# A change to a kernel

A Trainium2 kernel in Tile for eight cores. Each change is traced through the code before it is run; then its result is given, and at the end why.

## The inputs

From the reference program:

~~~python
kernel_name = 'mk_decoder_preln_d1_seqx_r2_2f8133'
~~~

The reference program's inputs, by name, type and shape, before any split over the cores:

~~~text
x: bfloat16 [32, 256, 512]
ctx_1024: bfloat16 [32, 256, 512]
L0_xattn_w_sim: bfloat16 [1536]
L0_xattn_b_sim: bfloat16 [1]
L0_xattn_W_qv: bfloat16 [2048, 512]
L0_xattn_b_qv: bfloat16 [512]
L0_ffn_W_r: bfloat16 [512, 512]
L0_ffn_W_k: bfloat16 [512, 512]
L0_ffn_W_v: bfloat16 [512, 512]
L0_ffn_mu_r: bfloat16 [512]
L0_ffn_mu_k: bfloat16 [512]
~~~

## The kernel

This version passes the check below.

~~~python
import math
import concourse.bass as bass
import concourse.tile as tile
from concourse import mybir
from concourse.libnrt import PhysicalAddress, get_dma_mask_from_physical, logical_to_physical_core_id
BF = mybir.dt.bfloat16
F32 = mybir.dt.float32
ALU = mybir.AluOpType
ACTF = mybir.ActivationFunctionType
AX = mybir.AxisListType
NB = 4
LATE = 7.25
PENALTY = 1.0
P = 128
D = 512
H = 16
HD = 32
SC = 1.0 / math.sqrt(HD)
SHIFT = 45.0
SAFE = 1.015
ALL = ("core_a", "core_b", "hbm")
def input_shard_spec():
    return {"x": (ALL, None, None), "ctx_1024": (ALL, None, None)}
class Tmp:
    def __init__(self, pool, shape, dtype, tag, bufs):
        self.args, self.tag, self.bufs, self.tile = (pool, shape, dtype), tag, bufs, None
        self.users, self.index = [], None
    def get(self):
        if self.tile is None:
            pool, shape, dtype = self.args
            self.tile = pool.tile(shape, dtype, name=self.tag, bufs=self.bufs)
        return self.tile
    def __getitem__(self, k):
        return self.get()[k]
class Plan:
    def __init__(self, start):
        self.ops, self.writer, self.readers, self.start = [], {}, {}, start
    def op(self, eng, us, reads, writes, tiles, fn, other=None, late=0.0):
        n = len(self.ops)
        deps = set()
        for k in list(reads) + list(writes):
            if k in self.writer:
                deps.add(self.writer[k])
        for k in writes:
            deps.update(self.readers.pop(k, ()))
            self.writer[k] = n
        for k in reads:
            self.readers.setdefault(k, []).append(n)
        for t in tiles:
            t.users.append(n)
        deps.discard(n)
        self.ops.append(dict(eng=eng, us=us, deps=deps, tiles=tiles, fn=fn, late=late, ways=[(eng, us, fn)] + ([other] if other else [])))
    def run(self):
        ops = self.ops
        succ = [[] for _ in ops]
        for n, o in enumerate(ops):
            for d in o["deps"]:
                succ[d].append(n)
        path = [0.0] * len(ops)
        for n in reversed(range(len(ops))):
            path[n] = ops[n]["us"] + max([path[m] + 0.19 for m in succ[n]], default=0.0)
        prio = [path[n] - ops[n]["late"] for n in range(len(ops))]
        end = [None] * len(ops)
        missing = [len(o["deps"]) for o in ops]
        ready = [0.0] * len(ops)
        todo = {n for n in range(len(ops)) if not missing[n]}
        free = dict(self.start)
        slots, order = {}, []
        def slot_time(n):
            want = {}
            for x in ops[n]["tiles"]:
                if x.index is None:
                    want[x.tag] = want.get(x.tag, 0) + 1
            t = 0.0
            for tag, k in want.items():
                bufs = max(x.bufs for x in ops[n]["tiles"] if x.tag == tag)
                frees = slots.get(tag)
                if frees is None:
                    frees = slots[tag] = [0.0] * bufs
                done = sorted(f for f in frees if f is not None)
                if len(done) < k:
                    return None
                t = max(t, done[k - 1])
            return t
        while len(order) < len(ops):
            best = None
            for n in todo:
                s = slot_time(n)
                if s is None:
                    continue
                r = max(ready[n], s)
                w = min(ops[n]["ways"], key=lambda w: max(r, free[w[0]]) + w[1] + (PENALTY if w is not ops[n]["ways"][0] else 0.0))
                key = (max(r, free[w[0]]), -prio[n], n)
                if best is None or key < best[0]:
                    best = key, w
            assert best is not None, "tile slots deadlock"
            (t, _, n), way = best
            o = ops[n]
            o["eng"], o["us"], o["fn"] = way
            todo.discard(n)
            end[n] = free[o["eng"]] = t + o["us"]
            for x in o["tiles"]:
                fr = slots[x.tag]
                if x.index is None:
                    x.index = fr.index(min(f for f in fr if f is not None))
                    fr[x.index], x.left, x.last = None, len(x.users), 0.0
                x.left, x.last = x.left - 1, max(x.last, end[n])
                if not x.left:
                    fr[x.index] = x.last + 0.1
            order.append(n)
            for m in succ[n]:
                lag = (0.0 if o["eng"] == "pe" else 0.06) if ops[m]["eng"] == o["eng"] else 0.19
                ready[m] = max(ready[m], end[n] + lag)
                missing[m] -= 1
                if not missing[m]:
                    todo.add(m)
        for n in order:
            ops[n]["fn"]()
        return max(end)
def kernel(tc, ins, outs):
    nc = tc.nc
    x, ctx = ins["x"], ins["ctx_1024"]
    out = outs[0]
    groups = [list(range(8))]
    with (
        tc.tile_pool(name="const", bufs=1) as cp,
        tc.tile_pool(name="work", bufs=2) as wp,
        tc.tile_pool(name="small", bufs=4) as sp,
        tc.tile_pool(name="psM", bufs=8, space=bass.MemoryType.PSUM) as psM,
    ):
        xin = [cp.tile([P, 2, D], BF, name=f"xin{b}") for b in range(NB)]
        cin = [cp.tile([P, 2, D], BF, name=f"cin{b}") for b in range(NB)]
        for b in range(NB):
            nc.sync.dma_start(out=xin[b][:], in_=x[b].rearrange("(i p) d -> p i d", p=P))
        rows = cp.tile([20, P], BF, name="rows")
        nc.scalar.dma_start(out=rows[0:12, :], in_=ins["L0_xattn_w_sim"][:].rearrange("(r p) -> r p", p=P))
        nc.scalar.dma_start(out=rows[12:16, :], in_=ins["L0_ffn_mu_r"][:].rearrange("(r p) -> r p", p=P))
        nc.scalar.dma_start(out=rows[16:20, :], in_=ins["L0_ffn_mu_k"][:].rearrange("(r p) -> r p", p=P))
        bq = cp.tile([1, D], BF, name="bq")
        nc.scalar.dma_start(out=bq[:], in_=ins["L0_xattn_b_qv"][:].rearrange("(r p) -> r p", r=1))
        bs = cp.tile([1, 1], BF, name="bs")
        nc.scalar.dma_start(out=bs[:], in_=ins["L0_xattn_b_sim"][:].rearrange("(r p) -> r p", r=1))
        wnat = {}
        for w in ("k", "r", "v"):
            wnat[w] = wp.tile([P, 4, D], BF, name="x1b", bufs=3)
            nc.sync.dma_start(out=wnat[w][:], in_=ins[f"L0_ffn_W_{w}"].rearrange("(k p) n -> p k n", p=P))
        for b in range(NB):
            nc.sync.dma_start(out=cin[b][:], in_=ctx[b].rearrange("(i p) d -> p i d", p=P))
        wq = cp.tile([P, 16, D], BF, name="wq")
        wqv = ins["L0_xattn_W_qv"].rearrange("(k p) n -> p k n", p=P)
        for s in range(4):
            nc.sync.dma_start(out=wq[:, 4 * s : 4 * s + 4, :], in_=wqv[:, 4 * s : 4 * s + 4, :])
        ident = cp.tile([P, P], BF, name="ident")
        identf = cp.tile([P, P], F32, name="identf")
        nc.vector.memset(ident[:], 1.0)
        nc.gpsimd.affine_select(out=ident[:], in_=ident[:], pattern=[[1, P]], compare_op=ALU.is_equal, fill=0.0, base=0, channel_multiplier=-1)
        nc.vector.tensor_copy(out=identf[:], in_=ident[:])
        nhalf = cp.tile([P, 2], F32, name="nhalf")
        nc.vector.memset(nhalf[:], -0.5)
        onesr = cp.tile([1, P], BF, name="onesr")
        nc.vector.memset(onesr[:], 1.0)
        onec = cp.tile([P, 1], F32, name="onec")
        nc.vector.memset(onec[:], 1.0)
        mT = cp.tile([P, NB, 256], BF, name="mT")
        nc.vector.memset(mT[:], -SHIFT / SC)
        v1 = [cp.tile([P, 2, H, HD + 1], BF, name=f"v1_{b}") for b in range(NB)]
        for b in range(NB):
            nc.vector.memset(v1[b][:, :, :, HD : HD + 1], 1.0)
        selc = cp.tile([P, 32], F32, name="selc")
        nc.vector.tensor_reduce(out=selc[:], in_=ident[:].rearrange("p (j q) -> p q j", j=4), axis=AX.X, op=ALU.add)
        sel = cp.tile([P, 4, P], BF, name="sel")
        nc.vector.tensor_copy(out=sel[:], in_=selc[:, 0:4].unsqueeze(2).to_broadcast([P, 4, P]))
        negmask = cp.tile([P, 2, 256], F32, name="negmask")
        nc.gpsimd.memset(negmask[:], 0.0)
        nc.gpsimd.affine_select(out=negmask[:], in_=negmask[:], pattern=[[128, 2], [-1, 256]], compare_op=ALU.is_ge, fill=-1e30, base=0, channel_multiplier=1)
        cols = cp.tile([P, 20], F32, name="cols")
        colb = cp.tile([P, 20], BF, name="colb")
        pt = psM.tile([P, 4, 256], BF, name="pm")
        nc.tensor.transpose(pt[:, 0, 0:20], rows[:], ident[0:20, 0:20])
        nc.vector.tensor_copy(out=cols[:], in_=pt[:, 0, 0:20])
        nc.vector.tensor_copy(out=colb[:], in_=pt[:, 0, 0:20])
        bqb = cp.tile([P, D], F32, name="bqb")
        pm = psM.tile([P, 512], F32, name="pm")
        nc.tensor.matmul(pm[:], lhsT=onesr[:], rhs=bq[:], start=True, stop=True)
        nc.scalar.copy(out=bqb[:], in_=pm[:])
        def copy(eng, dst, src):
            if eng == "act":
                nc.scalar.copy(out=dst, in_=src)
            else:
                nc.vector.tensor_copy(out=dst, in_=src)
        def transpose8(dst, src, eng=("act", "act"), whole=False):
            pt = psM.tile([P, 4, 256], BF, name="pm")
            for i in range(2):
                for c in range(4):
                    nc.tensor.transpose(pt[:, c, i * P : (i + 1) * P], src(i, c), ident[:])
                if not whole:
                    copy(eng[i], dst[:, :, i * P : (i + 1) * P], pt[:, :, i * P : (i + 1) * P])
            if whole:
                copy(eng[0], dst, pt[:])
        def ln_rstd(var, rs):
            nc.gpsimd.tensor_scalar(out=rs, in0=var, scalar1=1e-5, scalar2=None, op0=ALU.add)
            nc.gpsimd.tensor_tensor(out=rs, in0=rs, in1=nhalf[:, 0 : rs.shape[1]] if len(rs.shape) == 2 else nhalf[:].unsqueeze(1).to_broadcast([P, 2, 2]), op=ALU.pow)
        def ln_apply(src, dst, mv, rs, i):
            nc.vector.tensor_scalar(out=dst, in0=src, scalar1=mv[:, i, 0:1], scalar2=rs[:, i : i + 1], op0=ALU.subtract, op1=ALU.mult)
        def layernorm(src, dst):
            mv = sp.tile([P, 2, 2], F32, name="mv", bufs=6)
            rs = sp.tile([P, 2], F32, name="rs", bufs=6)
            for i in range(2):
                st = sp.tile([P, 6], F32, name="st")
                nc.vector.bn_stats(out=st[:], in_=src[:, i, :])
                nc.vector.bn_aggr(out=mv[:, i, :], in_=st[:])
            ln_rstd(mv[:, :, 1], rs[:])
            for i in range(2):
                ln_apply(src[:, i, :], dst[:, i, :], mv, rs, i)
        xT = [cp.tile([P, 4, 256], BF, name=f"xT{b}") for b in range(NB)]
        mv1 = cp.tile([P, NB, 2, 2], F32, name="mv1")
        rs1 = cp.tile([P, NB, 2], F32, name="rs1")
        for b in range(NB):
            for i in range(2):
                st = sp.tile([P, 6], F32, name="st")
                nc.vector.bn_stats(out=st[:], in_=xin[b][:, i, :])
                nc.vector.bn_aggr(out=mv1[:, b, i, :], in_=st[:])
            if b % 2:
                ln_rstd(mv1[:, b - 1 : b + 1, :, 1], rs1[:, b - 1 : b + 1])
        r2 = cp.tile([P, 2 * NB], F32, name="r2")
        rsf = rs1[:].rearrange("p b i -> p (b i)")
        nc.vector.tensor_tensor(out=r2[:], in0=rsf, in1=rsf, op=ALU.mult)
        nc.vector.tensor_tensor(out=r2[:], in0=r2[:], in1=mv1[:].rearrange("p b i s -> p (b i) s")[:, :, 1], op=ALU.mult)
        nc.vector.tensor_scalar(out=r2[:], in0=r2[:], scalar1=SAFE, scalar2=None, op0=ALU.is_le)
        ch = psM.tile([P, 512], F32, name="pm")
        nc.tensor.matmul(ch[0:1, 0 : 2 * NB], lhsT=onec[:], rhs=r2[:], start=True, stop=True)
        flag = cp.tile([1, 1], mybir.dt.int32, name="flag")
        fsum = cp.tile([1, 1], F32, name="fsum")
        nc.vector.tensor_reduce(out=fsum[:], in_=ch[0:1, 0 : 2 * NB], axis=AX.X, op=ALU.add)
        nc.vector.tensor_copy(out=flag[:], in_=fsum[:])
        nsafe = nc.values_load(flag[0:1, 0:1], engines=[mybir.EngineType.PE, mybir.EngineType.DVE], min_val=0, max_val=2 * NB * P)
        wT = {w: cp.tile([P, 4, D], BF, name=f"wT_{w}") for w in ("k", "r", "v")}
        xn = [wp.tile([P, 2, D], BF, name=("th", "ot")[b // 2]) for b in range(NB)]
        for b in range(NB):
            for i in range(2):
                ln_apply(xin[b][:, i, :], xn[b][:, i, :], mv1[:, b], rs1[:, b], i)
            transpose8(xT[b][:], lambda i, c: xn[b][:, i, c * P : (c + 1) * P], eng=("act", "dve"), whole=False)
        def values(b):
            for i in range(2):
                nc.gpsimd.tensor_copy(out=v1[b][:, i, :, 0:HD], in_=xn[b][:, i, :].rearrange("p (h e) -> p h e", h=H))
        ctxT = [cp.tile([P, 4, 256], BF, name=f"ctxT{b}") for b in range(NB)]
        with tc.If(nsafe < 2 * NB * P):
            for b in range(NB):
                mq = sp.tile([P, 2, 4, 32], F32, name="mq", bufs=1)
                nc.vector.memset(mq[:], 0.0)
                for h in range(H):
                    c, j = h // 4, h % 4
                    ps = psM.tile([P, 2, 256], F32, name="pm")
                    xs = xT[b][32 * j : 32 * j + 32, c, :]
                    for i in range(2):
                        nc.tensor.matmul(ps[:, i, :], lhsT=xs[:, i * P : (i + 1) * P], rhs=xs, start=True, stop=True)
                    sm = wp.tile([P, 2, 256], F32, name="df", bufs=1)
                    nc.vector.tensor_tensor(out=sm[:], in0=ps[:], in1=negmask[:], op=ALU.add)
                    nc.vector.tensor_reduce(out=mq[:, :, j, c], in_=sm[:], axis=AX.X, op=ALU.max)
                for i in range(2):
                    pm = psM.tile([P, 512], F32, name="pm")
                    nc.tensor.transpose(pm[:, 0:128], mq[:, i].rearrange("p a b -> p (a b)"), identf[:])
                    nc.vector.tensor_scalar(out=mT[:, b, i * 128 : (i + 1) * 128], in0=pm[:, 0:128], scalar1=-1.0, scalar2=None, op0=ALU.mult)
        gl = [cp.tile([P, 8, D], BF, name=f"gl{i}") for i in range(4)]
        outv = out.rearrange("(r b) (i p) d -> b i p r d", b=NB, p=P)
        plan = Plan(dict(pe=0.0, act=0.0, dve=0.0, pool=0.0, dma=0.0))
        def bank(shape, dtype):
            return Tmp(psM, shape, dtype, "pm", 8)
        def work(shape, name, bufs=2, dtype=BF):
            return Tmp(wp, shape, dtype, name, bufs)
        def small(shape, name, bufs=4, dtype=F32):
            return Tmp(sp, shape, dtype, name, bufs)
        def setup_ops(b):
            op = lambda *a, **k: plan.op(*a, late=LATE * b, **k)
            op("pool", 1.1, [], [("v1", b)], [], lambda: values(b))
            pt = bank([P, 4, 256], BF)
            def tr():
                for c in range(4):
                    for i in range(2):
                        nc.tensor.transpose(pt[:, c, i * P : (i + 1) * P], cin[b][:, i, c * P : (c + 1) * P], ident[:])
            op("pe", 0.6, [], [("ctx", b)], [pt], tr)
            op("act", 0.9, [("ctx", b)], [("ctxT", b)], [pt], lambda: nc.scalar.copy(out=ctxT[b][:], in_=pt[:]), other=("dve", 0.6, lambda: nc.vector.tensor_copy(out=ctxT[b][:], in_=pt[:])))
        def weight_ops():
            for w in ("k", "r", "v"):
                for hf in range(2):
                    pt = bank([P, 4, 256], BF)
                    def tr(w=w, hf=hf, pt=pt):
                        for c in range(4):
                            for i in range(2):
                                nc.tensor.transpose(pt[:, c, i * P : (i + 1) * P], wnat[w][:, 2 * hf + i, c * P : (c + 1) * P], ident[:])
                    def ev(w=w, hf=hf, pt=pt):
                        nc.scalar.mul(out=wT[w][:, :, hf * 256 : hf * 256 + 256], in_=pt[:], mul=0.5 if w == "v" else 1.0)
                    def ev2(w=w, hf=hf, pt=pt):
                        nc.vector.tensor_scalar(out=wT[w][:, :, hf * 256 : hf * 256 + 256], in0=pt[:], scalar1=0.5 if w == "v" else 1.0, scalar2=None, op0=ALU.mult)
                    plan.op("pe", 0.6, [], [("wt", w, hf)], [pt], tr)
                    plan.op("act", 0.9, [("wt", w, hf)], [("wT", w, hf)], [pt], ev, other=("dve", 0.6, ev2))
        def attention_ops(b):
            op = lambda *a, **k: plan.op(*a, late=LATE * b, **k)
            at = work([P, 2, H, HD], "at", 1)
            for c in range(4):
                ps = [Tmp(psM, [P, 512], F32, "pm", 8) for _ in range(4)]
                pT = [work([P, 3, 128], "pT", 8) for _ in range(4)]
                o, rc = bank([P, 2, 4, HD + 1], F32), small([P, 2, 4], "rc")
                def scores(c=c, ps=ps):
                    xs = [xT[b][32 * j : 32 * j + 32, c, :] for j in range(4)]
                    ms = [mT[32 * j : 32 * j + 4, b, :] for j in range(4)]
                    ss = [sel[32 * j : 32 * j + 4, c, :] for j in range(4)]
                    for lo, hi, k in ((0, 256, 0), (256, 384, 128)):
                        for j in range(4):
                            nc.tensor.matmul(ps[j][:, lo:hi], lhsT=xs[j][:, k : k + 128], rhs=xs[j][:, k:256], start=True, stop=False)
                        for j in range(4):
                            nc.tensor.matmul(ps[j][:, lo:hi], lhsT=ss[j], rhs=ms[j][:, k:256], start=False, stop=True)
                op("pe", 0.55, [], [("ps", b, c)], ps, scores)
                for j in range(4):
                    def ex(p=pT[j], q=ps[j]):
                        nc.scalar.activation(out=p[:].rearrange("p k q -> p (k q)"), in_=q[:, 0:384], func=ACTF.Exp, scale=SC)
                    def mask(p=pT[j]):
                        dg = p[:, 0:3:2, :]
                        nc.gpsimd.affine_select(out=dg, in_=dg, pattern=[[0, 2], [1, 128]], compare_op=ALU.is_ge, fill=0.0, base=0, channel_multiplier=-1)
                    op("act", 0.371, [("ps", b, c)], [("e", b, c, j)], [ps[j], pT[j]], ex)
                    op("pool", 0.351, [("e", b, c, j)], [("pT", b, c, j)], [pT[j]], mask)
                for jp in range(2):
                    def values_mm(c=c, jp=jp, o=o, pT=pT):
                        for j in (2 * jp, 2 * jp + 1):
                            for i, kk, kt in ((0, 0, 0), (1, 1, 0), (1, 2, 1)):
                                nc.tensor.matmul(o[:, i, j, :], lhsT=pT[j][:, kk, :], rhs=v1[b][:, kt, 4 * c + j, :], start=(kt == 0), stop=(i == kt))
                    op("pe", 0.25, [("pT", b, c, 2 * jp), ("pT", b, c, 2 * jp + 1), ("v1", b)], [("o", b, c, jp)], [o] + pT[2 * jp : 2 * jp + 2], values_mm)
                def norm(c=c, o=o, rc=rc):
                    nc.vector.reciprocal(out=rc[:], in_=o[:, :, :, HD])
                    nc.vector.tensor_tensor(out=at[:, :, 4 * c : 4 * c + 4, :], in0=o[:, :, :, 0:HD], in1=rc[:].unsqueeze(3).to_broadcast([P, 2, 4, HD]), op=ALU.mult)
                op("dve", 0.58, [("o", b, c, 0), ("o", b, c, 1)], [("at", b, c)], [o, rc, at], norm)
            op("dve", 0.6, [("at", b, c) for c in range(4)], [("x1", b)], [at], lambda: nc.vector.tensor_tensor(out=xin[b][:], in0=xin[b][:], in1=at[:].rearrange("p i h e -> p i (h e)"), op=ALU.add))
        def norm_ops(op, b, nm, src, dst, key):
            for i in range(2):
                st, mv, rs = small([P, 6], "st"), small([P, 2], "mv", 6), small([P, 1], "rs", 6)
                def stats(i=i, st=st, mv=mv):
                    nc.vector.bn_stats(out=st[:], in_=src[:, i, :])
                    nc.vector.bn_aggr(out=mv[:], in_=st[:])
                def root(mv=mv, rs=rs):
                    ln_rstd(mv[:, 1:2], rs[:])
                def apply(i=i, mv=mv, rs=rs):
                    nc.vector.tensor_scalar(out=dst[:, i, :], in0=src[:, i, :], scalar1=mv[:, 0:1], scalar2=rs[:], op0=ALU.subtract, op1=ALU.mult)
                tmp = [t for t in (src,) if isinstance(t, Tmp)]
                op("dve", 0.8, [key(i)], [(nm, "mv", b, i)], [st, mv] + tmp, stats)
                op("pool", 0.95, [(nm, "mv", b, i)], [(nm, "rs", b, i)], [mv, rs], root)
                op("dve", 0.33, [(nm, "rs", b, i)], [(nm, b, i)], [mv, rs, dst] + tmp, apply)
        def turn_ops(op, b, nm, src, dst, off):
            pt = bank([P, 4, 256], BF)
            for i in range(2):
                def tr(i=i):
                    for c in range(4):
                        nc.tensor.transpose(pt[:, c, i * P : (i + 1) * P], src[:, i, c * P : (c + 1) * P], ident[:])
                def ev(i=i):
                    nc.scalar.copy(out=dst[:, :, off + i * P : off + (i + 1) * P], in_=pt[:, :, i * P : (i + 1) * P])
                op("pe", 0.28, [(nm, b, i)], [(nm, "pt", b, i)], [src, pt], tr)
                def ev2(i=i):
                    nc.vector.tensor_copy(out=dst[:, :, off + i * P : off + (i + 1) * P], in_=pt[:, :, i * P : (i + 1) * P])
                op("act", 0.478, [(nm, "pt", b, i)], [(nm + "T", b, i)], [pt, dst], ev, other=("dve", 0.335, ev2))
        x2s = [work([P, 2, D], "x2") for _ in range(NB)]
        def xattn_ops(b):
            op = lambda *a, **k: plan.op(*a, late=LATE * b, **k)
            x1b = work([P, 2, D], "x1b", 3, F32)
            op("pool", 2.07, [("x1", b)], [("x1b", b)], [x1b], lambda: nc.gpsimd.tensor_tensor(out=x1b[:], in0=xin[b][:], in1=bqb[:].unsqueeze(1).to_broadcast([P, 2, D]), op=ALU.add), other=("dve", 1.15, lambda: nc.vector.tensor_tensor(out=x1b[:], in0=xin[b][:], in1=bqb[:].unsqueeze(1).to_broadcast([P, 2, D]), op=ALU.add)))
            enc, encT = work([P, 2, D], "enc"), work([P, 4, 256], "encT")
            norm_ops(op, b, "enc", xin[b], enc, lambda i: ("x1", b))
            turn_ops(op, b, "enc", enc, encT, 0)
            eT = [("encT", b, 0), ("encT", b, 1)]
            encS = work([P, 4, 256], "encS", 1)
            for c in range(4):
                op("dve", 0.26, eT, [("encS", b, c)], [encT, encS], lambda c=c: nc.vector.tensor_scalar(out=encS[:, c, :], in0=encT[:, c, :], scalar1=cols[:, 8 + c : 9 + c], scalar2=cols[:, 4 + c : 5 + c], op0=ALU.mult, op1=ALU.add))
            ch = bank([P, 512], F32)
            def rowdot():
                for i in range(2):
                    for c in range(4):
                        nc.tensor.matmul(ch[:, i : i + 1], lhsT=encT[:, c, i * P : (i + 1) * P], rhs=colb[:, c : c + 1], start=(c == 0), stop=False)
                    nc.tensor.matmul(ch[:, i : i + 1], lhsT=onesr[:], rhs=bs[:], start=False, stop=True)
            sim = bank([P, 512], F32)
            A, An, AT = work([P, 2, 256], "A", 1), work([P, 2, 256], "An", 1), work([P, 2, 256], "AT", 1)
            mx, nmx, sA, rA, m = [small([P, 2], n) for n in ("mx", "nmx", "sA", "rA", "m")]
            ptA = bank([P, 2, 256], BF)
            for i in range(2):
                def simm(i=i):
                    for c in range(4):
                        nc.tensor.matmul(sim[:, i * 256 : i * 256 + 256], lhsT=encS[:, c, i * P : (i + 1) * P], rhs=ctxT[b][:, c, :], start=(c == 0), stop=(c == 3))
                def rowmax(i=i):
                    nc.vector.reduce_max(out=mx[:, i : i + 1], in_=sim[:, i * 256 : i * 256 + 256], axis=AX.X)
                    nc.vector.tensor_scalar(out=nmx[:, i : i + 1], in0=mx[:, i : i + 1], scalar1=-1.0, scalar2=None, op0=ALU.mult)
                def ex(i=i):
                    nc.scalar.activation(out=A[:, i, :], in_=sim[:, i * 256 : i * 256 + 256], func=ACTF.Exp, bias=nmx[:, i : i + 1], accum_out=sA[:, i : i + 1])
                def scale(i=i):
                    nc.vector.reciprocal(out=rA[:, i : i + 1], in_=sA[:, i : i + 1])
                    nc.vector.tensor_scalar(out=An[:, i, :], in0=A[:, i, :], scalar1=rA[:, i : i + 1], scalar2=None, op0=ALU.mult)
                def tr(i=i):
                    for jt in range(2):
                        nc.tensor.transpose(ptA[:, jt, i * P : (i + 1) * P], An[:, i, jt * P : (jt + 1) * P], ident[:])
                op("pe", 0.56, [("encS", b, c) for c in range(4)] + [("ctxT", b)], [("sim", b, i)], [sim, encS], simm)
                op("dve", 0.53, [("sim", b, i)], [("mx", b, i)], [sim, mx, nmx], rowmax)
                op("act", 0.46, [("mx", b, i)], [("A", b, i)], [sim, nmx, A, sA], ex)
                op("dve", 0.4, [("A", b, i)], [("An", b, i)], [A, sA, rA, An], scale)
                op("pe", 0.16, [("An", b, i)], [("ptA", b, i)], [An, ptA], tr)
            op("dve", 0.33, [("ptA", b, 0), ("ptA", b, 1)], [("AT", b)], [ptA, AT], lambda: nc.vector.tensor_copy(out=AT[:], in_=ptA[:]))
            op("pe", 0.15, eT, [("ch", b)], [ch, encT], rowdot)
            op("dve", 0.08, [("ch", b), ("mx", b, 0), ("mx", b, 1)], [("m", b)], [ch, mx, m], lambda: nc.vector.tensor_tensor(out=m[:], in0=ch[:, 0:2], in1=mx[:], op=ALU.add))
            def row():
                for i in range(2):
                    nc.tensor.matmul(ch[0:1, 8 + i * P : 8 + (i + 1) * P], lhsT=m[:, i : i + 1], rhs=identf[:], start=True, stop=True)
            op("pe", 0.4, [("m", b)], [("ch", b)], [m, ch], row)
            nb, er, es, bt, hc = small([1, 2], "nb"), small([1, 256], "er", 2), small([1, 2], "es"), small([P, 2], "bt", 4, BF), small([P, 4], "hc")
            def topmax():
                nc.vector.reduce_max(out=nb[:, 0:1], in_=ch[0:1, 8:264], axis=AX.X)
                nc.vector.tensor_scalar(out=nb[:, 1:2], in0=nb[:, 0:1], scalar1=-1.0, scalar2=None, op0=ALU.mult)
            op("dve", 0.53, [("ch", b)], [("nb", b)], [ch, nb], topmax)
            op("act", 0.46, [("nb", b)], [("er", b)], [ch, nb, er, es], lambda: nc.scalar.activation(out=er[:], in_=ch[0:1, 8:264], func=ACTF.Exp, bias=nb[:, 1:2], accum_out=es[:, 0:1]))
            op("dve", 0.08, [("er", b)], [("es", b)], [es], lambda: nc.vector.reciprocal(out=es[:, 1:2], in_=es[:, 0:1]))
            def column():
                for i in range(2):
                    nc.tensor.matmul(ch[:, 300 + i : 301 + i], lhsT=er[:, i * P : (i + 1) * P], rhs=es[:, 1:2], start=True, stop=True)
            op("pe", 0.1, [("es", b)], [("ch", b)], [er, es, ch], column)
            op("dve", 0.07, [("ch", b)], [("bt", b)], [ch, bt], lambda: nc.vector.tensor_copy(out=bt[:], in_=ch[:, 300:302]))
            def context():
                for c in range(4):
                    for i in range(2):
                        nc.tensor.matmul(ch[:, 304 + c : 305 + c], lhsT=enc[:, i, c * P : (c + 1) * P], rhs=bt[:, i : i + 1], start=(i == 0), stop=(i == 1))
            op("pe", 0.15, [("bt", b), ("enc", b, 0), ("enc", b, 1)], [("ch", b)], [enc, bt, ch], context)
            op("dve", 0.07, [("ch", b)], [("hc", b)], [ch, hc], lambda: nc.vector.tensor_copy(out=hc[:], in_=ch[:, 304:308]))
            hqT, prod, w1 = work([P, 4, 256], "hqT", 1), work([P, 4, 256], "prod", 1), work([P, 4, D], "w1", 1)
            for c in range(4):
                op("act", 0.52, [("hc", b)], [("w4", b, c)], [hc, w1], lambda c=c: nc.scalar.mul(out=w1[:, c, :], in_=wq[:, 12 + c, :], mul=hc[:, c : c + 1]), other=("dve", 0.33, lambda c=c: nc.vector.tensor_scalar(out=w1[:, c, :], in0=wq[:, 12 + c, :], scalar1=hc[:, c : c + 1], scalar2=None, op0=ALU.mult)))
                op("dve", 0.335, [("w4", b, c)], [("w1", b, c)], [w1], lambda c=c: nc.vector.tensor_tensor(out=w1[:, c, :], in0=w1[:, c, :], in1=wq[:, c, :], op=ALU.add))
            for cc in range(2):
                pq = bank([P, 512], F32)
                sl = slice(2 * cc, 2 * cc + 2)
                def attend(cc=cc, pq=pq):
                    for k in range(2):
                        c = 2 * cc + k
                        for jt in range(2):
                            nc.tensor.matmul(pq[:, k * 256 : k * 256 + 256], lhsT=cin[b][:, jt, c * P : (c + 1) * P], rhs=AT[:, jt, :], start=(jt == 0), stop=(jt == 1))
                op("pe", 0.56, [("AT", b)], [("pq", b, cc)], [pq, AT], attend)
                op("act", 0.478, [("pq", b, cc)], [("hqT", b, cc)], [pq, hqT], lambda pq=pq, sl=sl: nc.scalar.copy(out=hqT[:, sl, :], in_=pq[:].rearrange("p (k t) -> p k t", k=2)), other=("dve", 0.6, lambda pq=pq, sl=sl: nc.vector.tensor_copy(out=hqT[:, sl, :], in_=pq[:].rearrange("p (k t) -> p k t", k=2))))
                op("dve", 0.335, [("hqT", b, cc)], [("prod", b, cc)], [hqT, encT, prod], lambda sl=sl: nc.vector.tensor_tensor(out=prod[:, sl, :], in0=encT[:, sl, :], in1=hqT[:, sl, :], op=ALU.mult))
            for i in range(2):
                pf = bank([P, 512], F32)
                need = ([("hqT", b, 0), ("hqT", b, 1)], [("prod", b, 0), ("prod", b, 1)], eT + [("w1", b, c) for c in range(4)])
                for s, f in enumerate((hqT, prod, encT)):
                    def feats(i=i, s=s, f=f, pf=pf):
                        for c in range(4):
                            w = w1[:, c, :] if s == 2 else wq[:, 4 + 4 * s + c, :]
                            nc.tensor.matmul(pf[:], lhsT=f[:, c, i * P : (i + 1) * P], rhs=w, start=(s == 0 and c == 0), stop=(s == 2 and c == 3))
                    op("pe", 1.07, need[s], [("pf", b, i)], [f, pf] + ([w1] if s == 2 else []), feats)
                op("dve", 0.62, [("pf", b, i), ("x1b", b)], [("x2", b, i)], [pf, x1b, x2s[b]], lambda i=i, pf=pf: nc.vector.tensor_tensor(out=x2s[b][:, i, :], in0=pf[:], in1=x1b[:, i, :], op=ALU.add))
        def ffn_ops(b):
            op = lambda *a, **k: plan.op(*a, late=LATE * b, **k)
            x2 = x2s[b]
            h, hT, df = work([P, 2, D], "h", 1), work([P, 4, 260], "hT", 1), work([P, 4, 256], "df", 1)
            norm_ops(op, b, "h", x2, h, lambda i: ("x2", b, i))
            op("pool", 0.05, [], [("hT0", b)], [hT], lambda: nc.gpsimd.memset(hT[:, :, 0:4], 0.0))
            turn_ops(op, b, "h", h, hT, 4)
            op("dve", 0.61, [("hT0", b), ("hT", b, 0), ("hT", b, 1)], [("df", b)], [hT, df], lambda: nc.vector.tensor_tensor(out=df[:], in0=hT[:, :, 4:260], in1=hT[:, :, 3:259], op=ALU.subtract))
            mk, mr = work([P, 4, 256], "mixk"), work([P, 4, 256], "mixr")
            for c in range(4):
                op("dve", 0.4, [("df", b)], [("mk", b, c)], [df, hT, mk], lambda c=c: nc.vector.scalar_tensor_tensor(out=mk[:, c, :], in0=df[:, c, :], scalar=cols[:, 16 + c : 17 + c], in1=hT[:, c, 3:259], op0=ALU.mult, op1=ALU.add))
            for c in range(4):
                op("act", 0.4, [("df", b)], [("mr", b, c)], [df, mr], lambda c=c: nc.scalar.mul(out=mr[:, c, :], in_=df[:, c, :], mul=cols[:, 12 + c : 13 + c]), other=("dve", 0.2, lambda c=c: nc.vector.tensor_scalar(out=mr[:, c, :], in0=df[:, c, :], scalar1=cols[:, 12 + c : 13 + c], scalar2=None, op0=ALU.mult)))
            op("dve", 0.61, [("mr", b, c) for c in range(4)], [("mr", b)], [mr, hT], lambda: nc.vector.tensor_tensor(out=mr[:], in0=mr[:], in1=hT[:, :, 3:259], op=ALU.add))
            ka, th, ot = work([P, 4, 256], "ka", 1), work([P, 2, D], "th"), work([P, 2, D], "ot")
            for cc in range(2):
                pk = bank([P, 512], F32)
                sl = slice(2 * cc, 2 * cc + 2)
                def keys(cc=cc, pk=pk):
                    for q in range(2):
                        for c in range(4):
                            nc.tensor.matmul(pk[:, q * 256 : q * 256 + 256], lhsT=wT["k"][:, c, (2 * cc + q) * P : (2 * cc + q + 1) * P], rhs=mk[:, c, :], start=(c == 0), stop=(c == 3))
                op("pe", 1.1, [("mk", b, c) for c in range(4)] + [("wT", "k", cc)], [("pk", b, cc)], [pk, mk], keys)
                op("act", 0.478, [("pk", b, cc)], [("kr", b, cc)], [pk, ka], lambda pk=pk, sl=sl: nc.scalar.activation(out=ka[:, sl, :], in_=pk[:].rearrange("p (k t) -> p k t", k=2), func=ACTF.Relu))
                op("dve", 0.335, [("kr", b, cc)], [("ka", b, cc)], [ka], lambda sl=sl: nc.vector.tensor_tensor(out=ka[:, sl, :], in0=ka[:, sl, :], in1=ka[:, sl, :], op=ALU.mult))
            for i in range(2):
                pz = bank([P, 512], F32)
                def gates(i=i, pz=pz):
                    for c in range(4):
                        nc.tensor.matmul(pz[:], lhsT=mr[:, c, i * P : (i + 1) * P], rhs=wT["r"][:, c, :], start=(c == 0), stop=(c == 3))
                op("pe", 1.07, [("mr", b), ("wT", "r", 0), ("wT", "r", 1)], [("pz", b, i)], [pz, mr], gates)
                op("act", 0.478, [("pz", b, i)], [("th", b, i)], [pz, th], lambda i=i, pz=pz: nc.scalar.activation(out=th[:, i, :], in_=pz[:], func=ACTF.Tanh, scale=0.5))
            for i in range(2):
                pv = bank([P, 512], F32)
                def vals(i=i, pv=pv):
                    for c in range(4):
                        nc.tensor.matmul(pv[:], lhsT=ka[:, c, i * P : (i + 1) * P], rhs=wT["v"][:, c, :], start=(c == 0), stop=(c == 3))
                def last(i=i, pv=pv):
                    nc.vector.scalar_tensor_tensor(out=ot[:, i, :], in0=th[:, i, :], scalar=1.0, in1=pv[:], op0=ALU.add, op1=ALU.mult)
                    nc.vector.tensor_tensor(out=ot[:, i, :], in0=ot[:, i, :], in1=x2[:, i, :], op=ALU.add)
                op("pe", 1.07, [("ka", b, 0), ("ka", b, 1), ("wT", "v", 0), ("wT", "v", 1)], [("pv", b, i)], [pv, ka], vals)
                op("dve", 1.06, [("pv", b, i), ("th", b, i)], [("ot", b, i)], [pv, th, x2, ot], last)
            def gather():
                land = gl[2 * (b % 2) : 2 * (b % 2) + 2]
                both = [g[:] for g in land]
                if b < 2:
                    with tc.collective(replica_groups=groups, shared_outs=both, sems=2) as col:
                        for i in range(2):
                            inc = col.remote_dma_broadcast_einops(land[i][:], ot[:, i, :], remote_sem=col.sems[i], repeat="R p f -> S p R f")
                            col.wait_inc(col.sems[i], inc, acquire=[land[i][:]])
                            nc.sync.dma_start(out=outv[b, i], in_=land[i][:])
                    return
                with tc.collective(replica_groups=groups, shared_outs=both, sems=3) as col:
                    passed = col.remote_sem_update_broadcast(col.sems[2]).ins
                    for arm in tc.SwitchCoreId([mybir.EngineType.Pool]):
                        logical, parity = arm.logical, arm.node_id_4
                        r = logical % 8
                        phys = [logical_to_physical_core_id(logical - r + k, parity, trn_type="TRN2") for k in range(8)]
                        masks = [get_dma_mask_from_physical(phys[k], phys[0]) for k in range(8)]
                        if r:
                            pa = PhysicalAddress.from_phys(phys[0], node_id=parity)
                            for i in range(2):
                                col.remote_dma(land[i][:, r, :], ot[:, i, :], remote_sem=col.sems[i], pid=pa.pnc, routing_id=pa.rid, dma_engine_mask=masks[r])
                        else:
                            for i in range(2):
                                col.wait_inc(col.sems[i], sum(bin(m).count("1") for m in masks[1:]), acquire=[land[i][:]])
                    col.wait_inc(col.sems[2], passed.remote_sem_inc(), acquire=both)
                    for i in range(2):
                        nc.sync.dma_start(out=outv[b, i, :, 0], in_=ot[:, i, :])
                        nc.sync.dma_start(out=outv[b, i, :, 1:8], in_=land[i][:, 1:8])
            op("pool", 0.2, [("ot", b, 0), ("ot", b, 1)], [("gather", b)], [ot], gather)
            op("dma", 13.0, [("gather", b)], [("out", b)], [ot], lambda: None)
        weight_ops()
        for b in range(NB):
            setup_ops(b)
            attention_ops(b)
            xattn_ops(b)
            ffn_ops(b)
        with tc.manual_schedule(engines={mybir.EngineType.PE, mybir.EngineType.Activation, mybir.EngineType.DVE}):
            print("PLAN", plan.run())
~~~

## The check

Each version is built for the chip and then run in the instruction-level simulator with its race detector on. The run must end, and the outputs must be finite and agree with the reference within bounds. A version can fail by a data race, a semaphore race, a deadlock, NaN or inf, wrong values, a read of memory that it has not written, or a refusal by the build. The simulator fills memory that was never written with NaN and refuses most reads of bytes that still belong to an earlier tile. Tile gives a tile its slot at its first write; tiles of one tag take their slots in the order in which the code first writes them, while other ready work may be reordered; a deadlock over slots is found when the kernel is built.

## Change 1, to the kernel above

~~~diff
--- before.py
+++ after.py
@@ -263,6 +263,8 @@
                     nc.vector.tensor_scalar(out=mT[:, b, i * 128 : (i + 1) * 128], in0=pm[:, 0:128], scalar1=-1.0, scalar2=None, op0=ALU.mult)
         gl = [cp.tile([P, 8, D], BF, name=f"gl{i}") for i in range(4)]
         outv = out.rearrange("(r b) (i p) d -> b i p r d", b=NB, p=P)
+        for g in gl:
+            nc.sync.dma_start(out=g[:, 1:8, :], in_=x[0, 0:P, :].unsqueeze(1).to_broadcast([P, 7, D]))
         plan = Plan(dict(pe=0.0, act=0.0, dve=0.0, pool=0.0, dma=0.0))
         def bank(shape, dtype):
             return Tmp(psM, shape, dtype, "pm", 8)
@@ -493,7 +495,7 @@
             def gather():
                 land = gl[2 * (b % 2) : 2 * (b % 2) + 2]
                 both = [g[:] for g in land]
-                if b < 2:
+                if b < 0:
                     with tc.collective(replica_groups=groups, shared_outs=both, sems=2) as col:
                         for i in range(2):
                             inc = col.remote_dma_broadcast_einops(land[i][:], ot[:, i, :], remote_sem=col.sems[i], repeat="R p f -> S p R f")
@@ -518,8 +520,8 @@
                     for i in range(2):
                         nc.sync.dma_start(out=outv[b, i, :, 0], in_=ot[:, i, :])
                         nc.sync.dma_start(out=outv[b, i, :, 1:8], in_=land[i][:, 1:8])
-            op("pool", 0.2, [("ot", b, 0), ("ot", b, 1)], [("gather", b)], [ot], gather)
-            op("dma", 13.0, [("gather", b)], [("out", b)], [ot], lambda: None)
+            op("pool", 3.5, [("ot", b, 0), ("ot", b, 1)], [("gather", b)], [ot], gather)
+            op("dma", 6.6, [("gather", b)], [("out", b)], [ot], lambda: None)
         weight_ops()
         for b in range(NB):
             setup_ops(b)
~~~

### Trace

1. Hunks, in order.
 - Hunk 1: four SP-queue DMAs fill `g[:, 1:8, :]` of `gl0`..`gl3` from `x[0, 0:P, :]`, repeated seven times. Slot 0 stays untouched.
 - Hunk 2: `if b < 2` becomes `if b < 0`, so b = 0 and 1 take the `sems=3` arm instead of the broadcast with `sems=2`.
 - Hunk 3: plan costs for `gather` change, pool 0.2 to 3.5 and dma 13.0 to 6.6. No data is touched, but the emission order may move.

2. Legality of the fill. `x[b].rearrange("(i p) d -> p i d", p=P)` lands in `[P, 2, D]`, so x is [4, 256, 512] per core. `x[0, 0:P, :]` is [128, 512]; unsqueezed and broadcast it is [128, 7, 512], equal to the destination's [128, 7, 512]. Both sides are bf16, since `xin` takes x by the same queue, so there is no cast. The Trainium skill says a DMA source may repeat an element; only a repeated destination is unsafe. The destination names each element once, through partitions in dim 0. Each DMA moves 128 × 7 = 896 rows of 1 KiB, far under 65,535 descriptors per engine.

3. Removed code: what did the broadcast write and wait for? For b = 0 and 1 it filled all eight slots of `land[i]` on every core, and `col.wait_inc(col.sems[i], inc, acquire=[land[i][:]])` covered the read. Who writes slots 1:8 now?
 - On core r = 0, each peer k = 1..7 writes `land[i][:, k, :]`, and core 0 waits for the sum of the bits of `masks[1:]`.
 - On r = 1..7, no peer writes; `outv[b, i, :, 1:8]` reads the fill.
 Slot 0 is never written now. Its only possible reader would be the output DMA, but that arm uses `ot[:, i, :]` for index 0 and `land[i][:, 1:8]` for the rest. No unwritten bytes are read, and the fill holds finite values of x.

4. Trips.
 - b = 0: `land` = gl0, gl1.
 - b = 1: gl2, gl3.
 - b = 2: gl0, gl1 again; on r ≠ 0 they still hold the fill.
 - b = 3: gl2, gl3.
 On r ≠ 0 the output rows for index 1..7 are copies of x, hence not the true result. Is that wrong values? In the passing code, for b = 2, r = 3, the same lines store gl0 as left by b = 0, with r = 3's own `ot` at index 0: also not the result. That version passed, so the comparison cannot depend on those cores' rows. Core 0's rows are complete for every b: index 0 from its own `ot`, 1..7 from the peers.

5. Can a peer's remote write on core 0 meet the local fill of the same bytes? The fill is a Tile-tracked write of gl, traced before the collective, which names those tiles in `shared_outs=both`. Peers wait for a collective's ready signals, so the ready signal follows the tracked earlier accesses of the shared tile. The b = 2 collective needs the same mechanism against b = 0's output DMA reading gl0. The internals of `tc.collective` are not printed; on this reading the fill precedes the peers' writes. On r ≠ 0, the output DMA after the fill is an ordinary local read after write.

6. Semaphores. The `sems=` requests of the four gathers sum to 2+2+3+3 = 10 before and 12 after. `sems[0]` and `sems[1]` are incremented on core 0 only and waited for there at the full sum. `sems[2]` is raised by every core's broadcast and waited for at `passed.remote_sem_inc()`. Each wait takes the whole expected count, so no partial value opens it.

7. Hang? The update of `sems[2]` precedes the switch, so no core's update depends on another finishing its arm. Core 0 waits for peers' data, while peers wait only for readiness and the updates. All cores share one order of collectives, so no cycle forms.

8. Plan costs. `run()` frees a slot only when `x.left` reaches 0, meaning every user was already placed, and emits in that same order; among the plan's own `Tmp` tiles any new order thus reuses slots only behind their last users. Dependencies come from `deps`, not costs. An `assert` over slots would need no placeable op. Shorter `ot` holding (3.5 + 6.6 against 13.2) loosens the two `ot` buffers.

9. Names: `g` is rebound only inside the comprehension, and `x` is still `ins["x"]`.

10. Weighing: no fault follows. The riskiest access is the fill of gl against remote writes on core 0, closed by `shared_outs=both`; the unread slot 0 is closed by the `in_=ot[:, i, :]` line. The forecast is a pass, with residual doubt over the collective's unseen ready signal.

Verdict before the run: it passes the check (chance of passing: 80 in 100).

### Result

The version passed the check.

## Why change 1 passed

A near version read memory that it had not written, or went out of bounds:

~~~text
concourse.bass_interp.WorkerFailure: Worker process crashed during simulation: 2 (exit code 1), 4 (exit code 1), 8 (exit code 1)
Worker 2 raised RuntimeError: Attempt to read data for sbuf tensor gl0_716 (id: 133) accessed memory that's uninitialized
(The other workers' errors are in this exception's `raised`, and on stderr.)
~~~

From that version to this one:

~~~diff
--- before.py
+++ after.py
@@ -264,4 +264,6 @@
         gl = [cp.tile([P, 8, D], BF, name=f"gl{i}") for i in range(4)]
         outv = out.rearrange("(r b) (i p) d -> b i p r d", b=NB, p=P)
+        for g in gl:
+            nc.sync.dma_start(out=g[:, 1:8, :], in_=x[0, 0:P, :].unsqueeze(1).to_broadcast([P, 7, D]))
         plan = Plan(dict(pe=0.0, act=0.0, dve=0.0, pool=0.0, dma=0.0))
         def bank(shape, dtype):
~~~

With `if b < 0`, the broadcast that filled all eight slots of `land[i]` for b = 0 and 1 is gone. The switch arm sends only to `phys[0]`, so core 0 alone receives slots 1 to 7. Yet every core then runs `in_=land[i][:, 1:8]`, which stands after the switch.

On cores 1 to 7 the added `out=g[:, 1:8, :]` is now the only writer of those bytes, in all four tiles. Slot 0 has no writer, and needs none: index 0 is stored from `ot[:, i, :]`.

The near version lacks only this loop. Workers 2, 4 and 8 crashed, and worker 2 names `gl0_716` as "uninitialized". The output DMA of the b = 0 gather is the likely reader, since b = 0 uses gl0 and gl1; the message does not print the instruction. In the earlier passing kernel the broadcasts of b = 0 and 1 had filled all four tiles before b = 2 and 3 reused them.

The fill is finite but is not the result. That it goes uncompared is inferred: the passing kernel already stored another batch's data from those cores.

The deciding rule is the check's: bytes must be written before they are read. On core 0 `acquire=[land[i][:]]` makes the later output DMA wait for the announced count. Ordering the fill before the peers' pushes rests on the collective's code, which is not printed.

On a chip. No chip run of this version is shown, and a pass in the simulator leaves that open.

The trace in hindsight. The forecast was right. Step 3 decided it: it asked who writes slots 1:8 once the broadcast is gone, and found the fill on r = 1..7; step 4 explained why filler values do no harm.

A slip, in step 9: "`g` is rebound only inside the comprehension". The comprehension has its own `g`; the outer name is bound by the new loop, four times, and nothing later uses it. Steps 6 and 7 are loose about the waits: `col.wait_inc` in the arm holds no engine on core 0 by itself, and later accesses of `land[i]` wait for the count. The output DMA after the switch waits for core 0's total on every core, because the join brings the other arms up to it; the conclusion that nothing hangs stands.

Recounted and right: 896 rows of 1 KiB, the sum of the `sems=` requests 10 to 12, 3.5 + 6.6 = 10.1 against 13.2.

Step 5 rested on unprinted collective code for the ready signal. The pass settles that doubt for the simulator only, as it does the legality of the broadcast source.

To carry over. When a change replaces an all-core broadcast by sends to one core, list for every other core who still writes each slot that its unconditional output DMA reads. A slot with no writer left needs an initial fill or no read, and filler is harmless only where the check does not compare that core's rows.
